# A change to a kernel

A Trainium2 kernel in raw Bass. Each change is traced through the code before it is run; then its result is given, and at the end why.

## The inputs

From the reference program:

~~~python
kernel_name = 'mk_conv_preact_d2_conv_nhwc128_r2_2c2d84'
~~~

The reference program's inputs, by name, type and shape:

~~~text
x: float32 [1, 256, 256, 64]
L0_conv_mask: float32 [1, 256, 256]
L0_conv_ln_in_w: float32 [64]
L0_conv_ln_in_b: float32 [64]
L0_conv_w_ap: float32 [64, 64]
L0_conv_b_ap: float32 [64]
L0_conv_w_ag: float32 [64, 64]
L0_conv_b_ag: float32 [64]
L0_conv_w_bp: float32 [64, 64]
L0_conv_b_bp: float32 [64]
L0_conv_w_bg: float32 [64, 64]
L0_conv_b_bg: float32 [64]
L0_conv_w_g: float32 [64, 64]
L0_conv_b_g: float32 [64]
L0_conv_w_z: float32 [64, 64]
L0_conv_b_z: float32 [64]
L0_conv_ln_out_w: float32 [64]
L0_conv_ln_out_b: float32 [64]
L1_conv_alpha_in: float32 [1]
L1_conv_beta_in: float32 [1]
L1_conv_W_la: float32 [64, 64]
L1_conv_b_la: float32 [64]
L1_conv_W_ga: float32 [64, 64]
L1_conv_b_ga: float32 [64]
L1_conv_W_lb: float32 [64, 64]
L1_conv_b_lb: float32 [64]
L1_conv_W_gb: float32 [64, 64]
L1_conv_b_gb: float32 [64]
L1_conv_alpha_o: float32 [1]
L1_conv_beta_o: float32 [1]
L1_conv_W_go: float32 [64, 64]
L1_conv_b_go: float32 [64]
L1_conv_W_lo: float32 [64, 64]
L1_conv_b_lo: float32 [64]
~~~

## The kernel

This version passes the check below. Parts that the changes do not touch are left out, as marked.

~~~python
import numpy as np
from contextlib import ExitStack
import concourse.bass as bass
from concourse import mybir
ROWS = 256
COLS = 256
CH = 64
P = 128
ROW = 2 * CH
GR = 4
NG = ROWS // GR
BANK = 512
CHUNK = 16
NQ = CH // CHUNK
LOAD_ROWS = 16
LOAD_SLOTS = 4
LG = LOAD_ROWS // GR
BR = 32
BG = BR // GR
NB = ROWS // BR
HR = 16
HG = HR // GR
HS = 4
AHEAD = 4
# ... lines 25 to 31 stand in the diff
EPS = 1e-5
# ... lines 33 to 40 stand in the diff
    f32 = mybir.dt.float32
    bf16 = mybir.dt.bfloat16
# ... lines 43 to 46 left out
    ds = bass.ds
# ... lines 48 to 52 left out
    with ctx:
        def sb(name, cols, dt=f32):
            return ctx.enter_context(nc.sbuf_tensor(name, [P, cols], dt))
        def sem(name):
            return ctx.enter_context(nc.semaphore(name))
# ... lines 58 to 61 left out
        CF = sb("CF", C_N)
        RAW = sb("RAW", W_N)
        EFF = sb("EFF", W_N)
        BROW = sb("BROW", ROW, bf16)
# ... lines 66 to 72 stand in the diff
        T = sb("T", 32)
        unscale = sb("unscale", P, bf16)
        table_tmp = sb("table_tmp", 12)
        PS = ctx.enter_context(nc.psum_tensor("PS", [P, 8, BANK], f32))
        w_hi, w_lo = (EFF[:, 0:W_Z].bitcast(f16)[:, i * W_Z:(i + 1) * W_Z] for i in range(2))
        def half(g, i):
            return halves[:, ds(g * (2 * BANK) + i * BANK, BANK)]
        ident = CF[:, C_ID:C_ID + P]
        group_mean = CF[:, C_GM:C_GM + P]
        ones = CF[:, C_ONES:C_ONES + P]
        bias_all = RAW[:, 0:W_Z]
        shift_all = EFF[:, W_Z:W_N]
# ... lines 85 to 91 left out
        NCF = part(L_N)
        maskn = part(2 * COLS)
        brow0 = part(W_N)
# ... lines 95 to 99 left out
        wW = part(W_N)
        lnb_col = part(P)
        lnb_all = part(P)
        diag = part(P)
        out_sq = part(P)
        assert at <= 2 * 2 * CHUNK * ROWS
# ... lines 106 to 122 stand in the diff
        consts_in = sem("consts_in")
        raw1_in = sem("raw1_in")
        brow1_in = sem("brow1_in")
# ... lines 126 to 131 left out
        dve_step = sem("dve_step")
        dve_chain = sem("dve_chain")
        s1_done = sem("s1_done")
        small_in = sem("small_in")
# ... lines 136 to 146 left out
        biases_ready = sem("biases_ready")
# ... lines 148 to 153 left out
        bc_done = sem("bc_done")
        zn_done = sem("zn_done")
# ... lines 156 to 162 stand in the diff
        st_ready = sem("st_ready")
        sqp_ready = sem("sqp_ready")
        acc_done = sem("acc_done")
# ... lines 166 to 174 left out
        g_done = sem("g_done")
# ... lines 176 to 184 left out
        def rounds(eng, body, n, peeled, last=None, done=0):
            for i in range(done, peeled):
                body(i)
            with eng.Fori(peeled, n if last is None else n - 1) as i:
                body(i)
            if last is not None:
                last(n - 1)
        def new_x_bank(g):
            return g % 2 + (0 if isinstance(g, int) and g >= NG - 2 else 2)
# ... lines 194 to 199 stand in the diff
        @block.sync
        def _(sp):
            def load_x(row, s):
                for h in range(2):
                    sp.dma_start(xs[:, s, h * LOAD_ROWS // 2:(h + 1) * LOAD_ROWS // 2, :],
                                 x_tok[:, ds(row + h * LOAD_ROWS // 2, LOAD_ROWS // 2), :]).then_inc(xs_in[s], 16)
            sp.dma_start(CF[:, :], consts).then_inc(ident_in, 16)
# ... lines 207 to 212 left out
            with sp.Fori(1, ROWS // LOAD_ROWS // LOAD_SLOTS) as t4:
                for s in range(LOAD_SLOTS):
                    row = sp.snap(t4 * (LOAD_SLOTS * LOAD_ROWS) + s * LOAD_ROWS)
# ... lines 216 to 293 left out
        def _(pe):
            def mm(dst, lhsT, rhs, start=True, stop=True):
                return nc.tensor.matmul(dst, lhsT, rhs, start=start, stop=stop)
# ... lines 297 to 317 left out
            def small(pairs):
                smalls[0] += 1
                pe.wait_ge(small_in, smalls[0])
                for args in pairs:
                    last = mm(*args)
                last.then_inc(small_out, 1)
# ... lines 324 to 326 left out
            pe.wait_ge(consts_in, 16 * N_CONSTS)
            cm, drop = NCF[:, L_CM:L_CM + P], NCF[:, L_DROP:L_DROP + P]
# ... lines 329 to 337 stand in the diff
                       (PS[:, 6, P:2 * P], cm, wW[:, W_Z:W_N]),
                       (PS[:, 6, 2 * P:3 * P], lnb_all, RAW[:, W_Z:W_N], True, False),
# ... lines 340 to 342 left out
            def spread_rstd(t, u):
# ... lines 344 to 346 left out
                mm(PS[:, 5 + u % 2, :], spread_sb[:, u * P:(u + 1) * P], parts3).then_inc(bc_done, 1)
            def round_(t):
                spread = 0
                for u in range(TG + 1):
# ... lines 351 to 354 left out
                    if u >= 1:
# ... lines 356 to 360 left out
                        mm(PS[0:96, 4, :], NCF[:, s0:s0 + 96], sq[:, v % 2], v == 0, v == TG - 1).then_inc(mm2_done, 1)
# ... lines 362 to 371 left out
                assert spread in (0, TG)
            rounds(pe, round_, NT, 2)
# ... lines 374 to 400 stand in the diff
                            for kq in range(2):
                                last = mm(PS[:, 4 + c % 4, jq * ROWS:(jq + 1) * ROWS],
                                          ab[:, kq, 2 * c + 1, jq::2], ab[:, kq, 2 * c, :], kq == 0, kq == 1)
# ... lines 404 to 417 stand in the diff
                    pe.wait_ge(lo_done, low_count(TG - 1))
# ... lines 419 to 425 stand in the diff
                w_out = (EFF if layer == 0 else RAW)[:, W_Z:W_N]
                base = NG * layer
                pe.wait_ge(free, CH * (layer + 1) if layer == 1 else CH)
                for step in range(NG + 3):
                    g = step
                    if g < NG:
# ... lines 432 to 435 left out
                        for r in range(GR):
                            last = nc.tensor.transpose(PS[:, 4 + g % 2, r * P:(r + 1) * P], pn[:, g % 2, r, :], ident)
# ... lines 438 to 446 stand in the diff
                        reached(pe, y_done, base + g - 1)
                        bank = PS[:, 6 + g % 2, :]
                        mm(bank, ONES3[:, :], BROW[:, :].unsqueeze(1).to_broadcast([P, GR, ROW]), True, False)
                        for r in range(GR):
                            last = mm(bank[:, r * P:(r + 1) * P], pt[:, g % 2, r * P:(r + 1) * P], w_out,
                                      False, r == GR - 1)
                        last.then_inc(z_done, 1)
                    g = step - 3
                    if layer == 0 and 0 <= g < NG:
# ... lines 456 to 462 left out
                        for r in range(GR):
                            row = g * GR + r
                            last = nc.tensor.transpose(PS[:, new_x_bank(g), r * P:(r + 1) * P],
# ... lines 466 to 468 left out
                    if layer == 1 and 0 <= g < NG:
# ... lines 470 to 473 left out
                        for r in range(GR):
                            dst = PS[:, 2 + g % 2, r * P:(r + 1) * P]
                            mm(dst, half(g, 0)[:, r * P:(r + 1) * P], unscale[:, :], True, False)
                            last = mm(dst, half(g, 1)[:, r * P:(r + 1) * P], unscale[:, :], False, True)
                        last.then_inc(x1back_done, 1)
                if layer == 0:
# ... lines 480 to 486 stand in the diff
                    small([(PS[:, 7, 2:3], group_mean, T[:, 3:4])])
                    small([(PS[:, 7, 4:6], ones, T[:, 10:12])])
        @block.scalar
        def _(act):
            def transposed(t4):
                for g in range(LG * LOAD_SLOTS):
                    n = t4 * (LG * LOAD_SLOTS) + g
                    act.wait_ge(tr_done, n + 1)
                    nc.scalar.activation(XT[:, ds(n * GR, GR), :].rearrange("p r n -> p (r n)"), PS[:, g % 4, :],
                                         ACT.Copy).then_inc(xt_ready, 1)
# ... lines 497 to 512 left out
            def centred(t, last=False):
# ... lines 514 to 522 left out
                if isinstance(t, int) and t == 0:
                    act.wait_ge(bound_ready, 1)
                    nc.scalar.activation(T[:, 23:24], T[:, 24:25], ACT.Sqrt).then_inc(bound_root, 1)
# ... lines 526 to 528 left out
            for u in range(TG):
                n = NG - TG + u
                act.wait_ge(zn_done, n + 1)
# ... lines 532 to 569 stand in the diff
                    load_table(ACT.Sigmoid)
                else:
# ... lines 572 to 576 left out
                def finish_steps(g0, n_steps, lo):
                    for k in range(n_steps):
                        g = g0 + k
                        if lo[0] <= k < lo[1]:
                            act.wait_ge(tb_done, g + (1 + base))
                            reached(act, z_done, g + (base - 1))
                            if layer == 1:
                                nc.scalar.activation(pt[:, k % 2], PS[:, 4 + k % 2, :], ACT.Identity,
                                                     bias=T[:, 8:9], scale=T[:, 6:7]).then_inc(pt_ready, 1)
                            else:
# ... lines 587 to 596 stand in the diff
                        if layer == 1 and lo[2] <= k < lo[3]:
                            act.wait_ge(gate_bias_added, g)
                            tile = sg[(k - 1) % 4]
                            nc.scalar.activation(tile, tile, ACT.Sigmoid).then_inc(sg_done, 1)
                        if layer == 0 and lo[2] <= k < lo[3]:
# ... lines 602 to 604 left out
                            bank = new_x_bank(h) if isinstance(h, int) else 2 + k % 2
                            nc.scalar.activation(half(h, 0), PS[:, bank, :], ACT.Identity, scale=T[:, 25:26]
                                                 ).then_inc(x1t_ready, 1)
                first = 4 if layer == 0 else 1
# ... lines 609 to 617 left out
        def _(pool):
            def low(n, u):
                pool.wait_ge(hi_done, n + 1)
                nc.gpsimd.tensor_tensor(half(n, 1), zn[:, u % 8], half(n, 0), ALU.subtract).then_inc(lo_done, 1)
            with pool.Fori(0, (NG - TG) // 8) as t:
                for u in range(8):
                    low(t * 8 + u, u)
            for u in range(TG):
# ... lines 626 to 638 stand in the diff
                    g = g0 + k
                    if lo[0] <= k < lo[1]:
                        s, u = (k // BG) % 2, k % BG
                        if u == 0:
                            pool.wait_ge(p_in[s], g0 * 4 + 64)
# ... lines 644 to 647 left out
                        dst = pn[:, k % 2].rearrange("p r (q c e) -> p q c r e", q=2, e=2)
                        rs = rstd2[:, 1, ds(g * GR, GR)].unsqueeze(1).unsqueeze(3)
                        nc.gpsimd.tensor_tensor(dst[:, 1], src[:, 1, :, u * GR:(u + 1) * GR, :],
                                                rs.to_broadcast([P, CH // 2, GR, 2]), ALU.mult).then_inc(pn_done_p, 1)
                    if lo[2] <= k < lo[3]:
                        h, slot, u = g - 3, (k - 3) // HG % HS, (k - 3) % HG
                        if u == 0:
                            pool.wait_ge(xb_in[slot], g0 * 2 + (32 if k >= 3 else 0))
                        pool.wait_ge(y_done, h + 1)
                        rows = xb[:, slot, u * GR:(u + 1) * GR, :].rearrange("p r m -> p (r m)")
                        nc.gpsimd.tensor_tensor(rows, rows, sg[(k + 1) % 4], ALU.add).then_inc(xadd_done, 1)
            quarter = [0]
            finish_steps(0, 16, (0, 16, 3, 16))
            with pool.Fori(1, NG // 16) as i:
# ... lines 662 to 680 stand in the diff
            counts = {"small": 0}
            def step(ins):
                steps[0] += 1
                ins.then_inc(dve_step, 1)
                dve.wait_ge(dve_step, steps[0])
            def answer():
                counts["small"] += 1
                dve.wait_ge(small_out, counts["small"])
            def col(i):
                return T[:, i:i + 1]
            V = nc.vector
            def final(ins, semaphore, value):
                ins.then_inc(semaphore, 1)
                dve.wait_ge(semaphore, value)
# ... lines 695 to 700 left out
            def group_norm(n, meanwhile=lambda: None):
                V.bn_aggr(T[:, 0:2], REC[:, :]).then_inc(small_in, 1)
# ... lines 703 to 706 left out
                V.scalar_tensor_tensor(col(3), col(7), col(7), col(1), ALU.mult, ALU.add).then_inc(small_in, 1)
                answer()
# ... lines 709 to 716 stand in the diff
                step(V.tensor_reduce(col(20), PS[:, 7, P:2 * P], mybir.AxisListType.X, ALU.max))
                step(V.tensor_scalar(col(20), col(20), 1e-30, None, ALU.max))
                step(V.reciprocal(col(21), col(20)))
            def power_of_two(dst, src):
                return V.tensor_scalar(dst.bitcast(i32), src.bitcast(i32), 0x7F800000, None, ALU.bitwise_and)
            def split3(dst, src, done):
# ... lines 723 to 727 left out
                step(V.tensor_tensor(spare, spare, spare_bf, ALU.subtract))
                done(V.tensor_copy(dst[64:65, :], spare[64:65, :]))
# ... lines 730 to 735 stand in the diff
                    n = t4 * (LG * LOAD_SLOTS) + g
# ... lines 737 to 744 left out
            V.tensor_scalar(cs, NCF[:, L_CM:L_CM + P], col(6), None, ALU.mult).then_inc(small_in, 1)
# ... lines 746 to 750 left out
            step(V.tensor_scalar(wW[:, W_Z:W_N], RAW[:, W_Z:W_N], VEC[:, V_OW:V_OW + 1], None, ALU.mult))
            step(V.tensor_scalar(lnb_col, NCF[:, L_ECOL:L_ECOL + P], VEC[:, V_LNB:V_LNB + 1], None, ALU.mult))
# ... lines 753 to 759 stand in the diff
            largest_weight()
            step(V.tensor_scalar(col(22), col(20), 1.0 / (W_TOP * Z_SCALE), None, ALU.mult))
# ... lines 762 to 766 left out
            V.tensor_scalar(col(24), col(24), 3.0, 1e-20, ALU.mult, ALU.add).then_inc(bound_ready, 1)
# ... lines 768 to 833 left out
            step(power_of_two(col(25), col(26)))
# ... lines 835 to 867 stand in the diff
                        if layer == 0:
                            reached(dve, acc_done, q * CHUNK + c)
                            V.tensor_tensor(S1[:, :], S1[:, :], st[:, s, :, c % 2], ALU.add).then_inc(s1_done, 1)
                            dve.wait_ge(sqp_ready, q * CHUNK + (c + 1))
                            dve.wait_ge(s1_done, q * CHUNK + (c + 1))
                            V.tensor_tensor(S2, S2, sqp, ALU.add).then_inc(acc_done, 1)
                        else:
                            V.bn_stats(REC[:, ds((q * CHUNK + c) * 6, 6)], st[:, s, :, c % 2]).then_inc(acc_done, 1)
                if layer == 0:
                    dve.wait_ge(lo_done, low_count(TG - 1))
# ... lines 878 to 886 stand in the diff
                    step(V.scalar_tensor_tensor(S1[:, :], S1[:, :], 1.0 / CH ** 2, S1[:, :], ALU.mult, ALU.mult))
                    step(V.scalar_tensor_tensor(var, S2, 1.0 / CH, S1[:, :], ALU.mult, ALU.subtract))
                    V.tensor_scalar(var, var, 0.0, EPS, ALU.max, ALU.add).then_inc(var_ready, 1)
                    dve.wait_ge(std_ready, NT + 2)
                    def rstd_rows(i):
                        def rows(tile):
# ... lines 893 to 914 left out
                def finish_steps(g0, n_steps, lo):
                    for k in range(n_steps):
                        g = g0 + k
                        if lo[0] <= k < lo[1]:
# ... lines 919 to 922 left out
                            for q in range(1 + layer):
# ... lines 924 to 926 left out
                                if layer == 0:
                                    rs = rstd2[:, q, ds(g * GR, GR)].unsqueeze(1).unsqueeze(3)
                                    ins = V.tensor_tensor(dst[:, q], tile, rs.to_broadcast([P, CH // 2, GR, 2]),
# ... lines 930 to 935 left out
                        if layer == 1 and lo[4] <= k < lo[5]:
                            if isinstance(g, int) and g <= AHEAD:
                                gates = range(AHEAD) if g == 1 else ()
                            else:
                                gates = (g - 1,)
# ... lines 941 to 950 stand in the diff
                                    sg[place % 4].rearrange("p (r m) -> p r m", m=ROW),
                                    PS[:, h if ahead else place % 2, :].rearrange("p (r m) -> p r m", m=ROW),
                                    col(28), bias, ALU.mult, ALU.add).then_inc(gate_bias_added, 1)
                        if lo[2] <= k < lo[3]:
# ... lines 955 to 959 left out
                            if layer == 1:
# ... lines 961 to 964 left out
                                rows = xb[:, (k - 2) // HG % HS, (k - 2) % HG * GR:((k - 2) % HG + 1) * GR, :]
# ... lines 966 to 986 left out
                if layer == 0:
# ... lines 988 to 994 left out
                    V.scalar_tensor_tensor(col(11), col(10), col(10), col(11), ALU.mult, ALU.add).then_inc(small_in, 1)
# ... lines 996 to 998 left out
                    V.tensor_scalar(col(16), col(7), -1.0, EPS, ALU.mult, ALU.add).then_inc(var_ready, 1)
# ... lines 1000 to 1002 left out
                    step(V.tensor_tensor(col(8), col(8), col(18), ALU.subtract))
# ... lines 1004 to 1018 stand in the diff
    par, c = k // CH, k % CH
    same = (par[:, None] == par[None, :])
    eye = np.eye(P)
    consts = np.zeros((P, C_N))
    consts[:, C_ID:C_ID + P] = eye
    consts[:, C_GM:C_GM + P] = (c[:, None] // 2 == c[None, :] // 2) / 4
# ... lines 1025 to 1030 stand in the diff
    for part in range(3):
        norm[k, L_SEL + 30 + 32 * part + par] = 1 / CH
# ... lines 1033 to 1036 left out
    for part in range(3):
        for u in range(TG):
# ... lines 1039 to 1046 stand in the diff
    from concourse.bass_utils import run_bass_kernel_spmd as run
    import ml_dtypes
# ... lines 1049 to 1065 stand in the diff
    bias0 = [L0 + n for n in ("b_ag", "b_bg", "b_ap", "b_bp", "b_g", "b_z")]
    bias1 = [L1 + n for n in ("b_ga", "b_gb", "b_la", "b_lb", "b_go", "b_lo")]
    vecs = [np.concatenate([a[L0 + n]] * 2) for n in ("ln_in_w", "ln_in_b", "ln_out_w", "ln_out_b")]
    vecs += [np.repeat(a[L1 + n], P) for n in ("alpha_in", "beta_in", "alpha_o", "beta_o")]
    consts, norm, spread, ones3 = shape_constants()
# ... lines 1071 to 1084 left out
    args = [nc.dram_tensor(n, v.shape, mybir.dt.from_np(v.dtype), kind="ExternalInput").ap()
# ... lines 1086 to 1090 left out
~~~

## The check

Each version is built for the chip and then run in the instruction-level simulator with its race detector on. The run must end, and the outputs must be finite and agree with the reference within bounds. A version can fail by a data race, a semaphore race, a deadlock, NaN or inf, wrong values, a read of memory that it has not written, or a refusal by the build. The simulator fills memory that was never written with NaN and refuses most reads of bytes that still belong to an earlier tile.

## Change 1, to the kernel above

~~~diff
--- before.py
+++ after.py
@@ -25,7 +25,10 @@
 SPREAD_LAG = 5
 TG = 16
 NT = NG // TG
-QW = 4 * 2 * CHUNK
+QW = 4 * CHUNK
+PR = 2 * GR
+NP = ROWS // PR
+AP = 2
 W_G = NQ * QW
 W_Z = W_G + ROW
 W_N = W_Z + ROW
@@ -33,8 +36,9 @@
 Z_SCALE = 2.0 ** 8
 W_TOP = 2.0 ** 13
 X_TOP = 2.0 ** 15
+BIAS_SHARE = 2.0 ** -20
 SEL = 32 * 2 + 2 + 2 * (TG - 1) + 30
-C_ID, C_GM, C_ONES, C_E0, C_NE0, C_N = 0, 128, 256, 384, 385, 386
+C_ID, C_GM, C_ONES, C_E0, C_NE0, C_E1, C_E2, C_N = 0, 128, 256, 384, 385, 386, 387, 388
 L_CM, L_DROP, L_SEL, L_ECOL, L_BSEL, L_N = 0, 128, 256, 384, 512, 640
 V_LNW, V_LNB, V_OW, V_OB, V_AI, V_BI, V_AO, V_BO, V_N = range(9)
 def build(nc, x, mask, w0, w1, bias0, bias1, vecs, consts, norm_consts, spread, ones3, out):
@@ -66,7 +70,8 @@
         ONES3 = sb("ONES3", P, bf16)
         MS = sb("MS", 2 * BANK)
         S1 = sb("S1", BANK)
-        WK = sb("WK", 7 * BANK)
+        WK = sb("WK", 8 * BANK)
+        BIASR = sb("BIASR", W_G, bf16)
         REC = sb("REC", 6 * NG)
         rows_tmp = sb("rows_tmp", 2 * ROWS // 4)
         VEC = sb("VEC", V_N)
@@ -106,17 +111,18 @@
         ab = AB[:, :].rearrange("p (q k r) -> p q k r", q=2, r=ROWS)
         ptb = AB[:, 0:2 * CH * BR * 2].rearrange("p (s m n) -> p s m n", s=2, n=2 * BR)
         xb = AB[:, 2 * CH * BR * 2:4 * CH * BR * 2].rearrange("p (s r m) -> p s r m", s=HS, m=ROW)
-        sig = WK[:, 0:4 * 256].rearrange("p (s t k) -> p s t k", s=4, k=2 * CHUNK)
-        st = WK[:, 1024:1024 + 4 * BANK].rearrange("p (s n e) -> p s n e", s=2, e=2)
-        sqp = WK[:, 6 * BANK:7 * BANK]
-        biased = [WK[:, 0:BANK], WK[:, BANK:2 * BANK], WK[:, 6 * BANK:7 * BANK], S1[:, :]]
+        sig = WK[:, 0:4 * BANK].rearrange("p (s q r k) -> p s q r k", s=4, q=2, k=2 * CHUNK)
+        st = WK[:, 4 * BANK:8 * BANK].rearrange("p (s n e) -> p s n e", s=2, e=2)
+        sqp = WK[:, 2 * BANK:3 * BANK]
         pn = WK[:, 0:2 * BANK].rearrange("p (s r m) -> p s r m", s=2, m=ROW)
-        pt = WK[:, 2 * BANK:4 * BANK].rearrange("p (s n) -> p s n", s=2)
+        pt = WK[:, 6 * BANK:8 * BANK].rearrange("p (s n) -> p s n", s=2)
         sg = [WK[:, 4 * BANK:5 * BANK], WK[:, 5 * BANK:6 * BANK], MS[:, 0:BANK], MS[:, BANK:2 * BANK]]
         maskT = MS[:, 0:BANK].rearrange("p (q r) -> p q r", q=2)
         S2 = MS[:, BANK:2 * BANK]
         brow1 = MS[:, 0:W_N]
-        spare, spare_bf = rows_tmp[:, :], WK[:, 2 * BANK:2 * BANK + P // 2].bitcast(bf16)
+        spare, spare_bf = rows_tmp[:, :], WK[:, 8 * BANK - P // 2:8 * BANK].bitcast(bf16)
+        bias_rest, bias_sum = WK[:, 4 * BANK:4 * BANK + W_G], WK[:, 5 * BANK:5 * BANK + W_G]
+        bias_part = WK[:, 6 * BANK:6 * BANK + W_G // 2].bitcast(bf16)
         rstd2 = S1[:, :].rearrange("p (q r) -> p q r", q=2)
         ident_in = sem("ident_in")
         mask_in = sem("mask_in")
@@ -156,7 +162,7 @@
         proj_done = [sem(f"proj_done{layer}") for layer in range(2)]
         sig_done = sem("sig_done")
         msk_done = sem("msk_done")
-        bias_added = sem("bias_added")
+        msk_done_v = sem("msk_done_v")
         gate_bias_added = sem("gate_bias_added")
         prod_done = [sem(f"prod_done{layer}") for layer in range(2)]
         ein_done = sem("ein_done")
@@ -194,6 +200,12 @@
         LOWS_V = [u for u in range(TG) if u % 3 == 1]
         def low_count(u):
             return NG - TG + sum(v not in LOWS_V for v in range(u + 1))
+        MASKS_V = (3,)
+        MASKS_P = 4 - len(MASKS_V)
+        def mask_tile(eng, n4, u):
+            rows = maskT[:, :, ds(n4 * (4 * PR) + u * PR, PR)]
+            return eng.tensor_tensor(sig[:, u], sig[:, u], rows.unsqueeze(3).to_broadcast([P, 2, PR, 2 * CHUNK]),
+                                     ALU.mult)
         def reached(eng, semaphore, value):
             if not isinstance(value, int) or value > 0:
                 eng.wait_ge(semaphore, value)
@@ -329,9 +341,9 @@
             bsel = NCF[0:2, L_BSEL:L_BSEL + P]
             small([(PS[:, 7, 4:5], cm, T[:, 8:9])])
             def fold_weights():
-                small([(PS[:, 5, :], drop, wW[:, 0:BANK], True, False),
-                       (PS[:, 5, :], lnb_col, RAW[:, 0:BANK], False, False),
-                       (PS[:, 5, :], bsel, brow0[0:2, 0:BANK], False, True),
+                small([(PS[:, 5, 0:W_G], drop, wW[:, 0:W_G], True, False),
+                       (PS[:, 5, 0:W_G], lnb_col, RAW[:, 0:W_G], False, False),
+                       (PS[:, 5, 0:W_G], bsel, brow0[0:2, 0:W_G], False, True),
                        (PS[:, 6, 0:P], drop, wW[:, W_G:W_Z], True, False),
                        (PS[:, 6, 0:P], lnb_col, RAW[:, W_G:W_Z], False, False),
                        (PS[:, 6, 0:P], bsel, brow0[0:2, W_G:W_Z], False, True),
@@ -374,27 +386,53 @@
             for layer in range(2):
                 free = sqp_ready if layer == 0 else st_ready
                 def rows_times(bank, g, r, column):
-                    dst = bank[:, r * QW:(r + 1) * QW]
+                    dst = bank[:, r * ROW:(r + 1) * ROW]
                     hi, lo = (half(g, i)[:, r * P:(r + 1) * P] for i in range(2))
-                    mm(dst, hi, w_hi[:, ds(column, QW)], True, False)
-                    mm(dst, hi, w_lo[:, ds(column, QW)], False, False)
-                    return mm(dst, lo, w_hi[:, ds(column, QW)], False, True)
-                def project(q, g):
-                    bank = PS[:, g % 8, :]
-                    if 4 <= g < 8:
-                        if not isinstance(q, int) or q > 0:
-                            pe.wait_ge(free, q * CHUNK + (g - 7 + CH * layer))
+                    mm(dst, hi, w_hi[:, ds(column, ROW)], True, False)
+                    mm(dst, hi, w_lo[:, ds(column, ROW)], False, False)
+                    return mm(dst, lo, w_hi[:, ds(column, ROW)], False, True)
+                def add_bias(q, n, first):
+                    for t in range(2):
+                        row = BIASR[t * CH:(t + 1) * CH, q * QW:(q + 1) * QW]
+                        last = mm(PS[:, 2 * (n % 4) + t, :], ONES3[t * CH:(t + 1) * CH, :],
+                                  row.unsqueeze(1).to_broadcast([CH, PR, QW]), first, not first)
+                    return last
+                def project(q, n, bias=True):
+                    s = n % 4
+                    if 2 <= n < 4:
+                        if q > 0:
+                            pe.wait_ge(free, q * CHUNK + (2 * n - 6 + CH * layer))
                     else:
-                        reached(pe, prod_done[0] if layer == 0 else bias_added, q * NG + (g - 7))
+                        reached(pe, prod_done[layer], q * NP + (n - 3))
+                    begun = layer == 1 and bias
+                    if begun:
+                        add_bias(q, n, True)
+                    for r in range(PR):
+                        g, at_r = 2 * n + r // GR, r % GR
+                        hi, lo = (half(g, i)[:, at_r * P:(at_r + 1) * P] for i in range(2))
+                        for i, (x, w) in enumerate(((hi, w_hi), (hi, w_lo), (lo, w_hi))):
+                            for t in range(2):
+                                half_rows = slice(t * CH, (t + 1) * CH)
+                                last = mm(PS[:, 2 * s + t, r * QW:(r + 1) * QW], x[half_rows, :],
+                                          w[half_rows, q * QW:(q + 1) * QW], r == 0 and i == 0 and not begun,
+                                          r == PR - 1 and i == 2 and (layer == 0 or begun))
+                    if layer == 0 or begun:
+                        last.then_inc(proj_done[layer], 1)
+                def project_gate(g):
                     for r in range(GR):
-                        last = rows_times(bank, g, r, q * QW)
-                    last.then_inc(proj_done[layer], 1)
+                        last = rows_times(PS[:, g if g < AHEAD else g % 2, :], g, r, W_G)
+                    last.then_inc(g_done, 1)
                 def chunk(q):
-                    for g in range(AHEAD, NG):
-                        project(q, g)
-                    for g in range(AHEAD):
-                        project(q + 1, g)
-                    pe.wait_ge(prod_done[layer], q * NG + NG)
+                    for n in range(AP, NP):
+                        project(q, n)
+                    if q < NQ - 1:
+                        for n in range(AP):
+                            project(q + 1, n)
+                    else:
+                        for g in range(AHEAD):
+                            pe.wait_ge(prod_done[layer], q * NP + (NP - 3 + g // 2))
+                            project_gate(g)
+                    pe.wait_ge(prod_done[layer], q * NP + NP)
                     for c in range(CHUNK):
                         reached(pe, free, q * CHUNK + (max(c - 3, 0) + CH * layer))
                         for jq in range(2):
@@ -404,14 +442,14 @@
                         last.then_inc(ein_done, 1)
                 if layer == 1:
                     small([(PS[:, 7, P:2 * P], ones, diag)])
-                    small([(PS[:, 5, :], shift_all, RAW[:, 0:BANK], False, True),
+                    small([(PS[:, 5, 0:W_G], shift_all[0:CH, :], RAW[0:CH, 0:W_G], False, True),
                            (PS[:, 6, 0:P], shift_all, RAW[:, W_G:W_Z], False, True)])
                     pe.wait_ge(x1split_done, NG)
                 pe.wait_ge(folded, layer + 1)
                 if layer == 0:
                     pe.wait_ge(lo_done, AHEAD)
-                for g in range(AHEAD):
-                    project(0, g)
+                for n in range(AP):
+                    project(0, n, bias=False)
                 if layer == 0:
                     for u in range(TG):
                         spread_rstd(NT - 1, u)
@@ -419,7 +457,10 @@
                     pe.wait_ge(lo_done_v, len(LOWS_V))
                 else:
                     pe.wait_ge(biases_ready, 1)
-                rounds(pe, chunk, NQ, 1 - layer)
+                    for n in range(AP):
+                        add_bias(0, n, False).then_inc(proj_done[1], 1)
+                for q in range(NQ):
+                    chunk(q)
                 if layer == 1:
                     small([(PS[:, 7, 0:1], ones, T[:, 0:1])])
                     small([(PS[:, 7, 2:3], ones, T[:, 3:4])])
@@ -438,9 +479,7 @@
                         last.then_inc(tb_done, 1)
                     if AHEAD <= g < NG:
                         pe.wait_ge(sg_done if layer == 0 else gate_bias_added, g - 1)
-                        for r in range(GR):
-                            last = rows_times(PS[:, g % 2, :], g, r, W_G)
-                        last.then_inc(g_done, 1)
+                        project_gate(g)
                     g = step - 1
                     if 0 <= g < NG:
                         pe.wait_ge(pt_ready, base + g + 1)
@@ -480,7 +519,7 @@
                     pe.wait_ge(brow1_in, 16)
                     pe.wait_ge(y_done, NG)
                     pe.wait_ge(pt_ready, NG)
-                    mm(PS[:, 5, :], ones[0:2, :], brow1[0:2, 0:BANK], True, False)
+                    mm(PS[:, 5, 0:W_G], ones[0:1, :], brow1[0:1, 0:W_G], True, False)
                     mm(PS[:, 6, P:2 * P], ones[0:2, :], brow1[0:2, W_Z:W_N])
                     mm(PS[:, 6, 0:P], ones[0:2, :], brow1[0:2, W_G:W_Z], True, False)
                     small([(PS[:, 7, 0:1], group_mean, T[:, 0:1])])
@@ -532,38 +571,39 @@
                 nc.scalar.activation(half(n, 0), zn[:, u % 8], ACT.Copy).then_inc(hi_done, 1)
             for layer in range(2):
                 base = NQ * NG * layer
-                def gates(q, g0, us):
+                def gates(q, n0, us):
                     for u in us:
-                        n = q * NG + (g0 + u)
-                        if layer == 0:
-                            act.wait_ge(proj_done[0], n + 1)
-                            reached(act, prod_done[0], n - 3)
-                            nc.scalar.activation(
-                                sig[:, u % 4],
-                                PS[:, u, :].rearrange("p (t k) -> p t k", k=4 * CHUNK)[:, :, 0:2 * CHUNK],
-                                ACT.Sigmoid, scale=T[:, 22:23]).then_inc(sig_done, 1)
-                        else:
-                            act.wait_ge(bias_added, n + 1)
-                            tile = biased[u % 4].rearrange("p (t k) -> p t k", k=4 * CHUNK)[:, :, 0:2 * CHUNK]
-                            nc.scalar.activation(tile, tile, ACT.Sigmoid).then_inc(sig_done, 1)
+                        n = q * NP + (n0 + u)
+                        act.wait_ge(proj_done[layer], n + 1)
+                        reached(act, prod_done[layer], n - 3)
+                        nc.scalar.activation(
+                            sig[:, u % 4],
+                            PS[:, 2 * u:2 * u + 2, :].rearrange("p q (r k) -> p q r k", k=4 * CHUNK)[:, :, :, 0:2 * CHUNK],
+                            ACT.Sigmoid, scale=T[:, 22:23] if layer == 0 else T[:, 28:29]).then_inc(sig_done, 1)
                 def chunk(q, last=False):
-                    gates(q, 0, range(AHEAD, 8))
-                    with act.Fori(1, NG // 8) as g8:
-                        gates(q, g8 * 8, range(8))
+                    if layer == 0:
+                        reached(act, acc_done, q * CHUNK)
+                    gates(q, 0, range(AP, 4))
+                    with act.Fori(1, NP // 4) as n4:
+                        gates(q, n4 * 4, range(4))
                     if not last:
-                        gates(q + 1, 0, range(AHEAD))
+                        gates(q + 1, 0, range(AP))
                     for c in range(CHUNK):
                         s = (c // 2) % 2
                         act.wait_ge(ein_done, q * CHUNK + (c + 1 + CH * layer))
                         if c % 2 == 0:
                             reached(act, p_stored[s], q * (16 * CHUNK // 4) + 16 * (c // 4 + CH // 4 * layer))
                             reached(act, acc_done, q * CHUNK + (max(c - 2, 0) + CH * layer))
-                        nc.scalar.activation(st[:, s, :, c % 2], PS[:, 4 + c % 4, :], ACT.Copy).then_inc(st_ready, 1)
-                        if layer == 0:
+                        if layer == 1:
+                            nc.scalar.activation(st[:, s, :, c % 2], PS[:, 4 + c % 4, :], ACT.Identity,
+                                                 scale=T[:, 29:30]).then_inc(st_ready, 1)
+                        else:
+                            nc.scalar.activation(st[:, s, :, c % 2], PS[:, 4 + c % 4, :], ACT.Copy
+                                                 ).then_inc(st_ready, 1)
                             reached(act, acc_done, q * CHUNK + c)
                             nc.scalar.activation(sqp, PS[:, 4 + c % 4, :], ACT.Square).then_inc(sqp_ready, 1)
-                gates(0, 0, range(AHEAD))
-                rounds(act, chunk, NQ, 1 - layer, lambda q: chunk(q, last=True))
+                gates(0, 0, range(AP))
+                rounds(act, chunk, NQ, 1, lambda q: chunk(q, last=True))
                 base = NG * layer
                 if layer == 0:
                     root(NT + 2, S1[:, :], sqp)
@@ -587,10 +627,7 @@
                                 nc.scalar.activation(pt[:, k % 2], PS[:, 4 + k % 2, :], ACT.Copy
                                                      ).then_inc(pt_ready, 1)
                                 ahead = isinstance(g, int) and g < AHEAD
-                                if ahead:
-                                    act.wait_ge(proj_done[0], NQ * NG + g + 1)
-                                else:
-                                    act.wait_ge(g_done, g - (AHEAD - 1))
+                                act.wait_ge(g_done, g + 1)
                                 reached(act, xadd_done, g - 3)
                                 nc.scalar.activation(sg[k % 4], PS[:, k if ahead else k % 2, :], ACT.Sigmoid,
                                                      scale=T[:, 22:23]).then_inc(sg_done, 1)
@@ -626,13 +663,12 @@
                 if u not in LOWS_V:
                     low(NG - TG + u, u)
             with pool.Fori(0, NQ) as q:
-                with pool.Fori(0, NG // 8) as g8:
-                    for u in range(8):
-                        pool.wait_ge(sig_done, q * NG + (g8 * 8 + (u + 1)))
-                        rows = maskT[:, :, ds(g8 * (8 * GR) + u * GR, GR)].rearrange("p q r -> p r q")
-                        tile = sig[:, u % 4].rearrange("p (r q) k -> p r q k", q=2)
-                        nc.gpsimd.tensor_tensor(tile, tile, rows.unsqueeze(3).to_broadcast([P, GR, 2, 2 * CHUNK]),
-                                                ALU.mult).then_inc(msk_done, 1)
+                with pool.Fori(0, NP // 4) as n4:
+                    for u in range(4):
+                        if u in MASKS_V:
+                            continue
+                        pool.wait_ge(sig_done, q * NP + (n4 * 4 + (u + 1)))
+                        mask_tile(nc.gpsimd, n4, u).then_inc(msk_done, 1)
             pool.wait_ge(weights_ready, 1)
             def finish_steps(g0, n_steps, lo):
                 for k in range(n_steps):
@@ -662,19 +698,6 @@
                 quarter[0] = i
                 finish_steps(i * 16, 16, (0, 16, 0, 16))
             finish_steps(NG, 3, (0, 0, 0, 3))
-            def product(q, g0, u):
-                pool.wait_ge(sig_done, q * NG + (g0 + (u + 1 + NQ * NG)))
-                v = biased[u % 4].rearrange("p (r q k) -> p r q k", q=2, k=4 * CHUNK)
-                rows = ab[:, :, :, ds(g0 * GR + u * GR, GR)].rearrange("p q k r -> p r q k")
-                nc.gpsimd.tensor_tensor(rows, v[:, :, :, 2 * CHUNK:4 * CHUNK], v[:, :, :, 0:2 * CHUNK], ALU.mult
-                                        ).then_inc(prod_done[1], 1)
-            with pool.Fori(0, NQ) as q:
-                pool.wait_ge(ein_done, q * CHUNK + CH)
-                for u in range(4):
-                    product(q, 0, u)
-                with pool.Fori(0, (NG - 4) // 12) as i:
-                    for u in range(12):
-                        product(q, i * 12 + 4, u)
         @block.vector
         def _(dve):
             steps = [0]
@@ -709,8 +732,13 @@
                 V.tensor_scalar(col(4), PS[:, 7, 2:3], EPS, None, ALU.add).then_inc(var_ready, 1)
                 step(rsqrt(col(6), col(4), col(5), n, col(7)))
                 step(V.scalar_tensor_tensor(col(8), col(2), -1.0, col(6), ALU.mult, ALU.mult))
-            def largest_weight(meanwhile=lambda: None):
+            def largest_weight(meanwhile=lambda: None, with_bias=False):
                 step(V.tensor_reduce(col(20), wW[:, 0:W_Z], mybir.AxisListType.X, ALU.max, apply_absolute_value=True))
+                if with_bias:
+                    dve.wait_ge(brow1_in, 16)
+                    step(V.tensor_reduce(T[0:2, 30:31], brow1[0:2, 0:W_G], mybir.AxisListType.X, ALU.max,
+                                         apply_absolute_value=True))
+                    step(V.scalar_tensor_tensor(col(20), col(30), BIAS_SHARE, col(20), ALU.mult, ALU.max))
                 V.tensor_scalar(diag, ident, col(20), None, ALU.mult).then_inc(small_in, 1)
                 meanwhile()
                 answer()
@@ -730,6 +758,7 @@
             step(V.memset(BROW[:, :], 0.0))
             step(V.memset(S1[:, :], 0.0))
             step(V.memset(S2, 0.0))
+            step(V.memset(col(30), 0.0))
             step(V.memset(parts3[96:P, :], 1.0))
             def record(t4):
                 for g in range(LG * LOAD_SLOTS):
@@ -753,7 +782,7 @@
             V.tensor_scalar(lnb_all, ones, VEC[:, V_OB:V_OB + 1], None, ALU.mult).then_inc(small_in, 1)
             answer()
             w_all = wW[:, 0:W_Z]
-            step(V.tensor_copy(wW[:, 0:BANK], PS[:, 5, :]))
+            step(V.tensor_copy(wW[:, 0:W_G], PS[:, 5, 0:W_G]))
             step(V.tensor_copy(wW[:, W_G:W_Z], PS[:, 6, 0:P]))
             step(V.tensor_copy(EFF[:, W_Z:W_N], PS[:, 6, P:2 * P]))
             step(V.tensor_tensor(out_sq, EFF[:, W_Z:W_N], EFF[:, W_Z:W_N], ALU.mult))
@@ -835,33 +864,27 @@
             step(V.tensor_scalar(unscale[:, :], ident, col(24), None, ALU.mult))
             rounds(dve, normalise_round, NT, 1, lambda t: normalise_round(t, last=True), done=1)
             for layer in range(2):
-                def products(q, g8):
-                    for u in range(8):
-                        n = q * NG + (g8 * 8 + u)
-                        dve.wait_ge(msk_done, n + 1)
-                        v = PS[:, u, :].rearrange("p (r q k) -> p q k r", q=2, k=4 * CHUNK)
-                        w = sig[:, u % 4].rearrange("p (r q) k -> p q k r", q=2)
-                        V.tensor_tensor(ab[:, :, :, ds(g8 * (8 * GR) + u * GR, GR)], v[:, :, 2 * CHUNK:4 * CHUNK, :],
-                                        w, ALU.mult).then_inc(prod_done[0], 1)
-                def add_biases(q, g0, us):
-                    for u in us:
-                        n = q * NG + (g0 + u)
-                        dve.wait_ge(proj_done[1], n + 1)
-                        reached(dve, prod_done[1], n - 3)
-                        bias = bias_all[:, ds(q * QW, QW)].unsqueeze(1).to_broadcast([P, GR, QW])
-                        V.scalar_tensor_tensor(biased[u % 4].rearrange("p (r m) -> p r m", m=QW),
-                                               PS[:, u, :].rearrange("p (r m) -> p r m", m=QW), col(28), bias,
-                                               ALU.mult, ALU.add).then_inc(bias_added, 1)
-                def chunk(q, last=False):
-                    if layer == 0:
-                        with dve.Fori(0, NG // 8) as g8:
-                            products(q, g8)
-                    else:
-                        add_biases(q, 0, range(AHEAD, 8))
-                        with dve.Fori(1, NG // 8) as g8:
-                            add_biases(q, g8 * 8, range(8))
-                        if not last:
-                            add_biases(q + 1, 0, range(AHEAD))
+                def products(q, n4):
+                    for u in range(4):
+                        n = q * NP + (n4 * 4 + u)
+                        if layer == 0:
+                            if u + 1 in MASKS_V:
+                                dve.wait_ge(sig_done, n + 2)
+                                mask_tile(V, n4, u + 1).then_inc(msk_done_v, 1)
+                            if u in MASKS_V:
+                                dve.wait_ge(msk_done_v, q * (NP // 4) + n4 + 1)
+                            else:
+                                dve.wait_ge(msk_done, q * (NP // 4 * MASKS_P) + n4 * MASKS_P + (u + 1))
+                        else:
+                            dve.wait_ge(sig_done, n + (1 + NQ * NP))
+                        v = PS[:, 2 * u:2 * u + 2, :].rearrange("p q (r k) -> p q k r", k=4 * CHUNK)
+                        w = sig[:, u].rearrange("p q r k -> p q k r")
+                        dst = ab[:, :, :, ds(n4 * (4 * PR) + u * PR, PR)]
+                        V.tensor_tensor(dst, v[:, :, 2 * CHUNK:4 * CHUNK, :], w, ALU.mult
+                                        ).then_inc(prod_done[layer], 1)
+                def chunk(q):
+                    with dve.Fori(0, NP // 4) as n4:
+                        products(q, n4)
                     for c in range(CHUNK):
                         s = (c // 2) % 2
                         dve.wait_ge(st_ready, q * CHUNK + (c + 1 + CH * layer))
@@ -878,9 +901,8 @@
                     dve.wait_ge(lo_done_v, len(LOWS_V))
                     rounds(dve, chunk, NQ, 1)
                 else:
-                    add_biases(0, 0, range(AHEAD))
                     split3(BROW[:, :], EFF[:, W_Z:W_N], step)
-                    rounds(dve, chunk, NQ, 0, lambda q: chunk(q, last=True))
+                    rounds(dve, chunk, NQ, 0)
                 dve.wait_ge(acc_done, CH * (layer + 1))
                 if layer == 0:
                     var = sqp
@@ -941,10 +963,8 @@
                             for h in gates:
                                 ahead = isinstance(h, int) and h < AHEAD
                                 place = h if ahead else (k - 1)
-                                if ahead:
-                                    dve.wait_ge(proj_done[1], NQ * NG + h + 1)
-                                else:
-                                    dve.wait_ge(g_done, h + (1 + NG - 2 * AHEAD))
+                                dve.wait_ge(g_done, h + (1 + NG))
+                                if not ahead:
                                     reached(dve, xadd_done, h + (base - 3))
                                 bias = bias_all[:, W_G:W_Z].unsqueeze(1).to_broadcast([P, GR, ROW])
                                 V.scalar_tensor_tensor(
@@ -1004,15 +1024,27 @@
                     step(V.scalar_tensor_tensor(col(8), col(8), col(13), VEC[:, V_BI:V_BI + 1], ALU.mult, ALU.add))
                     step(V.tensor_tensor(col(27), col(6), col(24), ALU.mult))
                     step(V.tensor_scalar(w_all, RAW[:, 0:W_Z], col(27), None, ALU.mult))
-                    largest_weight(lambda: V.tensor_scalar(shift_all, ones, col(8), None, ALU.mult).then_inc(small_in, 1))
+                    largest_weight(lambda: V.tensor_scalar(shift_all, ones, col(8), None, ALU.mult).then_inc(small_in, 1),
+                                   with_bias=True)
                     step(V.tensor_scalar(w_all, w_all, col(21), W_TOP, ALU.mult, ALU.mult))
                     step(V.tensor_copy(w_hi, w_all))
                     final(V.tensor_tensor(w_lo, w_all, w_hi, ALU.subtract), folded, 2)
                     step(V.tensor_scalar(col(28), col(20), 1.0 / W_TOP, None, ALU.mult))
+                    step(V.tensor_tensor(col(29), col(28), col(28), ALU.mult))
                     answer()
-                    step(V.tensor_copy(bias_all[:, 0:BANK], PS[:, 5, :]))
                     step(V.tensor_copy(bias_all[:, W_G:W_Z], PS[:, 6, 0:P]))
-                    final(V.tensor_copy(EFF[:, W_Z:W_N], PS[:, 6, P:2 * P]), biases_ready, 1)
+                    step(V.tensor_copy(EFF[:, W_Z:W_N], PS[:, 6, P:2 * P]))
+                    step(V.tensor_scalar(bias_rest, PS[:, 5, 0:W_G], col(21), W_TOP, ALU.mult, ALU.mult))
+                    step(V.tensor_copy(bias_part, bias_rest))
+                    step(V.tensor_scalar(bias_sum, bias_part, CF[:, C_E0:C_E0 + 1], None, ALU.mult))
+                    step(V.tensor_tensor(bias_rest, bias_rest, bias_part, ALU.subtract))
+                    step(V.tensor_copy(bias_part, bias_rest))
+                    step(V.scalar_tensor_tensor(bias_sum, bias_part, CF[:, C_E1:C_E1 + 1], bias_sum,
+                                                ALU.mult, ALU.add))
+                    step(V.tensor_tensor(bias_rest, bias_rest, bias_part, ALU.subtract))
+                    step(V.tensor_copy(bias_part, bias_rest))
+                    final(V.scalar_tensor_tensor(BIASR[:, :], bias_part, CF[:, C_E2:C_E2 + 1], bias_sum,
+                                                 ALU.mult, ALU.add), biases_ready, 1)
     return nc
 def shape_constants():
     k = np.arange(P)
@@ -1025,6 +1057,8 @@
     consts[:, C_ONES:C_ONES + P] = 1
     consts[:, C_E0] = c == 0
     consts[:, C_NE0] = c != 0
+    consts[:, C_E1] = c == 1
+    consts[:, C_E2] = c == 2
     norm = np.zeros((P, L_N))
     norm[:, L_CM:L_CM + P] = eye - same / CH
     norm[:, L_DROP:L_DROP + P] = (eye - (same & (c[:, None] == 0))) * (c[None, :] != 0)
@@ -1039,8 +1073,7 @@
             for q in range(2):
                 spread[32 * part + 2 * u + q, u, (par == q) & (c != 0)] = Z_SCALE
     spread[96, :, c == 0] = Z_SCALE
-    ones3 = np.zeros((P, P))
-    ones3[[0, 32, 64]] = 1
+    ones3 = np.ones((P, P))
     return consts, norm, spread.reshape(P, TG * P), ones3
 def kernel(**inputs):
     import concourse.bacc as bacc
@@ -1049,17 +1082,17 @@
     a = {k: np.asarray(v) for k, v in inputs.items()}
     def weights(gate_a, gate_b, lin_a, lin_b, gate_o, lin_o):
         four = np.stack([gate_a, gate_b, lin_a, lin_b], 1).reshape(CH, 2, 2, NQ, CHUNK)
-        four = four.transpose(0, 3, 1, 4, 2).reshape(CH, NQ, CH)
-        cols = np.concatenate([four, gate_o[:, None], lin_o[:, None]], 1)
-        gap = np.zeros_like(cols)
-        even = np.stack([cols, gap], 2).reshape(CH, W_N)
-        odd = np.stack([gap, cols], 2).reshape(CH, W_N)
+        four = four.transpose(0, 3, 1, 4, 2).reshape(CH, W_G)
+        gap = np.zeros((CH, CH), four.dtype)
+        even = np.concatenate([four, gate_o, gap, lin_o, gap], 1)
+        odd = np.concatenate([four, gap, gate_o, gap, lin_o], 1)
         return np.ascontiguousarray(np.concatenate([even, odd], 0))
     def biases(gate_a, gate_b, lin_a, lin_b, gate_o, lin_o):
         four = np.stack([gate_a, gate_b, lin_a, lin_b], 0).reshape(2, 2, NQ, CHUNK)
-        cols = np.concatenate([four.transpose(2, 0, 3, 1).reshape(NQ, CH), gate_o[None], lin_o[None]], 0)
-        gap = np.zeros_like(cols)
-        return np.stack([np.stack([cols, gap], 1).reshape(W_N), np.stack([gap, cols], 1).reshape(W_N)], 0)
+        four = four.transpose(2, 0, 3, 1).reshape(W_G)
+        gap = np.zeros(CH, four.dtype)
+        return np.stack([np.concatenate([four, gate_o, gap, lin_o, gap]),
+                         np.concatenate([four, gap, gate_o, gap, lin_o])], 0)
     L0, L1 = "L0_conv_", "L1_conv_"
     names0 = [L0 + n for n in ("w_ag", "w_bg", "w_ap", "w_bp", "w_g", "w_z")]
     names1 = [L1 + n for n in ("W_ga", "W_gb", "W_la", "W_lb", "W_go", "W_lo")]
~~~

### Trace

1. Hunks in order.
- Constants: QW 128→64, so W_G=256, W_Z=384, W_N=512. New PR=8, NP=32, AP=2, BIAS_SHARE, C_E1, C_E2.
- Buffers: WK grows to 8 banks, BIASR is new. `sig` is WK banks 0–3, `st` 4–7, `sqp` 2, `pt` 6–7. `spare_bf` is WK's tail, `bias_*` sit in WK 4–6. `biased` goes.
- Semaphores: `bias_added` out, `msk_done_v` in. `mask_tile` is new.
- PE: `project` uses two 64-row halves into banks 2s and 2s+1. Layer 1 bias goes through matmuls, gates through `project_gate` and `g_done`. The chunk loop is unrolled.
- ACT: sigmoid reads PSUM in both layers, and layer 1 `st` is scaled by col 29.
- Pool: masks u=0..2 only, and its layer 1 products go.
- DVE: masks u=3 and does both layers' products. It builds BIASR and widens `largest_weight`.
- Host: weight and bias layouts, `ones3` all ones.

2. Space. Visible tensors per partition: CF 1552, RAW 2048, EFF 2048, BROW 256, ONES3 256, MS 4096, S1 2048, WK 16384, BIASR 512, REC 1536, rows_tmp 512, VEC 32, T 128, unscale 256, table_tmp 48, in all 31712 bytes. Lines 58–61 are left out; `half` indexes 64·1024 two-byte elements (131072), and AB, if fp32, is 65536. Sum 228320 of 229376. The same sum before was lower by 520 (+2048 WK, +512 BIASR, +8 CF, −1024 each for RAW and EFF). It fits by 1056 unless an unseen tensor fills that. Not settled, but no printed line refuses it.

3. Do the PSUM accumulation bits survive the new `project`? In layer 0, only r=0, i=0 has start, once in each of banks 2s and 2s+1. By the Trainium skill's PSUM page that clears the whole bank's bits, so r=1..7 overwrite on their first matmul and add on the next two. Layer 1 with `begun`: `add_bias(q, n, True)` writes all 8·64=512 columns with start, then everything adds. For `bias=False`, projection starts the bank and `add_bias(0, n, False)` adds afterwards, and only it increments `proj_done[1]`. One increment per tile either way. Row half t always goes to bank 2s+t, so two row tiles do not share a bank within a projection.

4. Bank reuse by PE. Tile n sits in slot n%4, last held by n−4, so count n−3 is needed: `q * NP + (n - 3)`. For project(1,0): 29, which covers tile 28. Tiles 2 and 3 reuse einsum banks 4–7: n=2 waits q·16−2, covering c=12,13 of the prior chunk; n=3 waits q·16, covering c=14,15. Last chunk: gate g=0 waits q·32+29 (slot 0), g=2 waits +30 (slot 1). Layer 1, q=0, n=2 writes banks 4 and 5 with no free wait, but `pe.wait_ge(biases_ready, 1)` comes first, after DVE's reads of 5, 6 and 7. Layer 0, q=0 has the full `lo_done` waits before it.

5. Can DVE's mask of u=3, issued before product u=2, block the ring? At n4=0 it waits `sig_done` n+2=4. ACT's tile 3 needs projection 3 (no product count) and count 0. Middle n4=3: tile 15 needs count 12, and DVE has already done tiles 0–13. Last, n4=7: tile 31 needs 28, done. Pool's count for u=2 is q·24+n4·3+3, which matches three masks a trip. u=3 waits `msk_done_v` q·8+n4+1, which is the right trip. No cycle.

6. Does `sqp` (WK bank 2) collide with sig slot 2? ACT writes sqp in the c loop after `ein_done`, and PE began that loop after `prod_done` q·32+32, so slot 2's mask and product are over. The next chunk's early gates touch slots 0 and 1 only. Slot 2 is rewritten after `reached(act, acc_done, q * CHUNK)`, so DVE's `S2` add has read sqp. At the end of layer 0 `var = sqp` is read by ACT's root, long before layer 1's gates. Closed.

7. `st`, `pt`, `sg` and scratch. In layer 0's finish, ACT waits `tb_done` before pt and sg writes; that follows pn, which follows loading p. The loads' wait on stores is in left-out SP lines. bias_rest, bias_sum and bias_part overlay sg and pt: DVE writes them after an answer that PE gives behind its pt reads, and behind `y_done`. `split3` uses WK's tail before DVE's first layer 1 product, and ACT's st writes wait on `ein_done` after all 32 products. Ordered.

8. Pool's removed products had `ein_done` waits. Does DVE keep them for `ab`? Before chunk q+1 DVE has waited every `st_ready` of chunk q, and ACT raised those after `ein_done`. For q=0 of layer 1, ab overlays ptb and xb: DVE waits `sig_done` 129, from ACT, from `proj_done[1]`, from PE after `x1split_done` NG. Pool's adds and PE's transposes are behind that. `sig_done` base NQ·NP=128 matches the 128 layer 0 gates.

9. Gate counts. `g_done` now rises for every g: ACT waits g+1, DVE h+1+64. PE waits g−1 before bank g%2; g=6 needs tile 4, count 5. Right. The four early gates sit in banks 0–3, which einsum does not write.

10. Values. Weight columns per chunk are 32 gate then 32 linear, each (c, a/b), matching `[:, 0:2*CHUNK]` and `2*c+1`, `2*c`. Bank t is column parity t, as ab and maskT index it, and rows are 8n+r. `drop` keeps parities apart. The rows of L_ECOL and L_BSEL are filled in left-out lines, and both halves now share columns, so these must fold the bias per parity. That cannot be read here. Layer 1's raw product carries 1/col28 per factor, hence col28² after the einsum, which is `col(29)`; sigmoid uses col 28.

11. BIASR: three bf16 parts go to rows c=0, 1, 2 of each 64-row half, and the sum against ones restores the bias. All-ones ONES3 is harmless for BROW: it is memset to zero and only split rows are filled. Layer 1's bias sum uses `ones[0:1]` and `shift_all[0:CH]`, so shared columns are not counted twice. col 30 is memset before the two-partition reduction, which waits `brow1_in`. col 28 and col 29 are stepped before `biases_ready`, hence before ACT's first layer 1 gate. Scaled bias is capped near 2^33, so its square is small for fp32.

12. Legality. Products read one PSUM tensor and one SBUF tensor, with three free dims. `mask_tile` has two SBUF inputs, both from partition 0. Matmul halves start at partitions 0 and 64 on both operands. Pool touches no PSUM.

13. No printed line shows a fault. What stays open is the unseen space total and the fill of L_ECOL and L_BSEL. The riskiest new access is sqp on sig slot 2, closed by `reached(act, acc_done, q * CHUNK)`. The expectation is a pass.

Verdict before the run: it passes the check (chance of passing: 77 in 100).

### Result

The version passed the check. It also gave the right result on a Trainium2 chip.

## Why change 1 passed

A near version failed with a data race:

~~~text
PsumBankConflict: PSUM bank conflict (core 0): PE WRITE(PS) and the earlier DVE READ(PS) both use PSUM bank 6, partitions 0-31, and nothing orders them: the earlier instruction is DVE instruction #896 and engine PE is only synchronized with DVE instructions through #894.
Prior Instruction I-24128 : DVE TensorCopy wait:S[dve_step]>=103 out=[dt.float32@EFF_set+384:[[512, 128], [1, 128]]] in=[dt.float32@PS_set+3200:[[4096, 128], [1, 128]]]  update:S[dve_step]++1
[cut]
~~~

From that version to this one:

~~~diff
--- before.py
+++ after.py
@@ -1033,4 +1033,6 @@
                     step(V.tensor_tensor(col(29), col(28), col(28), ALU.mult))
                     answer()
+                    step(V.tensor_copy(bias_all[:, W_G:W_Z], PS[:, 6, 0:P]))
+                    step(V.tensor_copy(EFF[:, W_Z:W_N], PS[:, 6, P:2 * P]))
                     step(V.tensor_scalar(bias_rest, PS[:, 5, 0:W_G], col(21), W_TOP, ALU.mult, ALU.mult))
                     step(V.tensor_copy(bias_part, bias_rest))
@@ -1044,6 +1046,4 @@
                     final(V.scalar_tensor_tensor(BIASR[:, :], bias_part, CF[:, C_E2:C_E2 + 1], bias_sum,
                                                  ALU.mult, ALU.add), biases_ready, 1)
-                    step(V.tensor_copy(bias_all[:, W_G:W_Z], PS[:, 6, 0:P]))
-                    step(V.tensor_copy(EFF[:, W_Z:W_N], PS[:, 6, P:2 * P]))
     return nc
 def shape_constants():
~~~

The easiest break is PSUM bank 6 at the start of layer 1. In `project`, the `free` wait sits under `if q > 0`. So at q=0, n=3 PE reaches banks `2 * (n % 4) + t`, that is 6 and 7, with no `free` wait, and `prod_done` is not consulted on that branch. What holds PE back is `pe.wait_ge(biases_ready, 1)`, before `chunk(0)`.

That wait is enough because both copies out of bank 6, into `bias_all[:, W_G:W_Z]` and `EFF[:, W_Z:W_N]`, are `step`s. Each waits on `dve_step` before the final BIASR instruction raises `biases_ready`.

The near version had these two copies after that increment. Its message names the second one: `EFF_set+384` is W_Z, and `PS_set+3200` is 6·512+128, the bank 6 slice `P:2 * P`. PE was synchronized only through DVE #894, likely the BIASR instruction, while the copy is #896. The PE writer is not identified; likely it is the bias matmul or first projection of n=3.

The message gives the deciding rule: a PE write and a DVE read of one bank and quadrant need an order. The Trainium skill's PSUM page agrees, and says a collision raises an error and spoils data. The near version on a chip: not run.

The trace in hindsight. The forecast was right. Step 4 decided it: `biases_ready` comes "after DVE's reads of 5, 6 and 7". It named only n=2 on banks 4 and 5; n=3 on banks 6 and 7 has the same gap and is where the near version failed. Step 13 ranked `sqp` as the riskiest access instead.

Step 11 is false in "Scaled bias is capped near 2^33". Of the bias terms, `largest_weight` takes only `brow1` into its maximum, while the `shift_all` product is added to the bias outside that bound.

Step 2's "It fits by 1056" measures against 229376 bytes, where the Trainium skill's SBUF page leaves about 208 KiB after DMA scratch. AB's type and other tensors are in left-out lines, as are the rows of L_ECOL and L_BSEL in step 10. The pass settles both doubts for this build.

To carry over. When a semaphore that releases PE is raised by one instruction of a DVE sequence, list every PSUM bank PE then writes without another wait, and check that each DVE read of those banks completes before the increment.
